# A change to a kernel

A Trainium2 kernel in raw Bass. Each change is traced through the code before it is run; then its result is given, and at the end why.

## The inputs

From the reference program:

~~~python
kernel_name = 'mk_gnn_resnorm_d1_gnn_r32_a475a3'
~~~

The reference program's inputs, by name, type and shape:

~~~text
x: float32 [3125, 128]
src: int32 [53125]
dst: int32 [53125]
edge_attr_64: float32 [53125, 64]
L0_gnn_eps: float32 [3]
L0_gnn_edge_W: float32 [3, 64, 128]
L0_gnn_edge_b: float32 [3, 128]
L0_gnn_W1: float32 [3, 128, 128]
L0_gnn_b1: float32 [3, 128]
L0_gnn_bn_g: float32 [3, 128]
L0_gnn_bn_b: float32 [3, 128]
L0_gnn_bn_mean: float32 [3, 128]
L0_gnn_bn_var: float32 [3, 128]
L0_gnn_W2: float32 [3, 128, 128]
L0_gnn_b2: float32 [3, 128]
L0_gnn_ln_g: float32 [128]
L0_gnn_ln_b: float32 [128]
~~~

## The kernel

This version passes the check below. Parts that the changes do not touch are left out, as marked.

~~~python
import concourse.bass as bass
from concourse import mybir
from contextlib import ExitStack
NODES, FEAT, EDGE_FEAT, LAYERS, EDGES = 3125, 128, 64, 3, 53125
EPS = 1e-5
P = 128
BANK_COLS = 512
QUAD = 4
BLOCK_QUADS = 4
BLOCK_TILES = QUAD * BLOCK_QUADS
BLOCK_EDGES = BLOCK_TILES * P
BODIES = -(-EDGES // (2 * BLOCK_EDGES))
BLOCKS = 2 * BODIES
EDGE_TILES = BLOCKS * BLOCK_TILES
# ... lines 15 to 18 left out
NODE_TILE = -(-NODES // BLOCKS)
NODE_TILES = BLOCKS
NODES_PAD = NODE_TILES * NODE_TILE
SORT_WINDOW = 144
WINDOW = 64
OVERLAP = BANK_COLS - NODE_TILE
GROUP = BANK_COLS // FEAT
GROUPS = -(-NODE_TILES // GROUP)
GROUP_COLS = GROUP * NODE_TILE
B2_PARTS = 3
VECS = 6
SLICES = 25
SLICE = NODES // SLICES
HALF = BLOCK_TILES // 2
FIRST = (0, 1, 2, 3, 5, 6, 8, 9, 11, 13, 14, 16, 17, 19, 21, 22)
SPAN = (3, 3, 4, 5, 4, 5, 4, 5, 5, 4, 5, 4, 5, 4, 3, 3)
SPANS = max(SPAN)
RUNS = (((0, 8), (0, 8), (0, 8), (2, 8), (3, 8)), ((8, 16), (8, 16), (8, 16), (8, 14), (8, 13)))
PAIRS_OF = [sum(b - a for a, b in runs) for runs in RUNS]
PAIRS = max(PAIRS_OF)
CHUNKS = ((0, 8), (8, 14), (14, SLICES))
CHUNK_OF_QUAD = (0, 1, 2, 2)
MIDDLE = 1562
SRT_COLS = LAYERS * FEAT + 2
HOT_COLS = QUAD * (SORT_WINDOW + WINDOW) // 2
# ... lines 44 to 49 stand in the diff
RANK_GROUPS = ((0, 3), (3, 8), (8, BODIES))
RANKS_FROM = {1: 1, 14: 2}
RANK_STEPS = 7
SPLIT_FROM = 32
ATTR_SLOTS = 3
SCAN_PAD = 16
C_MASK, C_FIRST, C_LOW, C_HIGH = 0, 256, 256 + SORT_TILES, 256 + SORT_TILES + SLICES
C_BASE, C_NODE = C_HIGH + SLICES, C_HIGH + SLICES + BODIES
C_COLS = C_NODE + SPANS
def node(l, t):
    return l * NODE_TILES + t + 1
def pair_at(t, k):
    runs = RUNS[t // HALF]
    return sum(b - a for a, b in runs[:k]) + t - runs[k][0]
def constants():
    import numpy as np
    c = np.zeros((P, C_COLS), np.float32)
    c[:, C_MASK:C_MASK + 256] = np.tril(np.ones((BLOCK_TILES, BLOCK_TILES)), -1).reshape(1, -1)
    c[:, C_FIRST:C_FIRST + SORT_TILES] = np.tile(np.array(FIRST) + MIDDLE, BODIES)
    for s in range(SLICES):
# ... lines 70 to 75 left out
def build(nc, x, attr, src, dst, dst_first, tabs, edge_w, edge_b, vecs, w1, w2, b2, ln_g, ln_b, tables, srt, ep, relrow, kept, hotrow, out):
# ... lines 77 to 79 left out
    NT = NODE_TILE
    with ExitStack() as ctx:
# ... lines 82 to 92 left out
        z_sum = sb("z_sum", [P, (NODE_TILES - 1) * NT + BANK_COLS])
# ... lines 94 to 99 left out
        zT_all = z_sum[:, 0:NODES_PAD]
# ... lines 101 to 117 left out
        zeros_b = sb("zeros_b", [1, BANK_COLS], bf16)
# ... lines 119 to 128 left out
        iota_i = first_use(BANK_COLS, i32)
        iota_f = sb("iota_f", [P, BANK_COLS])
# ... lines 131 to 143 left out
        bank_i = first_use(BLOCKS * (BLOCK_QUADS + 1), i32).rearrange("p (b k) -> p b k", b=BLOCKS)
        bank_f = first_use(BLOCKS * (BLOCK_QUADS + 1)).rearrange("p (b k) -> p b k", b=BLOCKS)
# ... lines 146 to 150 left out
        meta_u = z_sum[:, 0:2 * SORT_TILES].rearrange("p (c d) -> p c d", d=2)
# ... lines 152 to 158 left out
        relc = z_sum[:, (NODE_TILES - 1) * NT + BANK_COLS - 2 * P:]
# ... lines 160 to 164 left out
        hot_s = sb("hot_s", [P, 2, QUAD * SORT_WINDOW])
        hot_p = sb("hot_p", [P, 2, QUAD * WINDOW], bf16)
# ... lines 167 to 172 left out
        hot_g = [words.bitcast(f8).rearrange("p (h e) -> p h e", h=2) for words in
                 (early_words[:, hots_words:hots_words + hot_words], region[:, 0:hot_words])]
        later = early_words[:, hots_words + hot_words:]
        last_p = later[:, 0:2 * QUAD * FEAT].rearrange("p (h e) -> p h e", h=2)
        def node_buffer(n):
            at = hot_words + n * TAIL * FEAT
            return region[:, at:at + TAIL * FEAT].rearrange("p (h d) -> p h d", h=TAIL)
        x_first = later[0:NT, 2 * QUAD * FEAT:2 * QUAD * FEAT + 4 * FEAT].rearrange("p (s h d) -> p s h d", s=2, h=2)
        x_eps, norm = node_buffer(0)[0:NT], node_buffer(1)[0:NT]
        zT, hT = node_buffer(2)[:, :, 0:NT], node_buffer(3)[:, :, 0:NT]
        attr_x = sb("attr_x", [P, ATTR_SLOTS, QUAD * P])
        rest_p = attr_x[:, 0:2, :]
        stage_p = terms[:, 0:6, :].rearrange("p (h k) e -> p h (k e)", h=2)
        one_s = xr[:, 0:SORT_TILES * SLICES // 2].bitcast(bf16).rearrange("p (c s) -> p c s", s=SLICES)
        scan = [words[:, 0:BODIES * (SCAN_PAD + SLICES)].rearrange("p (g s) -> p g s", s=SCAN_PAD + SLICES)
                for words in (region, xr[:, SORT_TILES * SLICES // 2:])]
        scratch = z_sum[:, 2 * SORT_TILES:]
        g_pre, g_msgs, g_attr = terms[:, 0:2, :], terms[:, 2:4, :], terms[:, 4:8, :]
        src_t = sb("src_t", [P, BLOCK_QUADS, QUAD], i32)
        onehot_all = region[:, 0:GROUP_COLS]
# ... lines 193 to 204 stand in the diff
            return bank(h)[:, second * P:second * P + NT]
        def tail_y(h):
            return ps[0:NT, h * BANK_COLS + 2 * P:h * BANK_COLS + 2 * P + FEAT]
        def x_part(part, s):
            words = xr if part == 1 else xs
            return words[0:SLICE, :].bitcast(bf16)[:, 2 * s * FEAT + (part < 2):2 * (s + 1) * FEAT:2]
        def even_blocks(columns):
            return columns.rearrange("p (j two t) -> p j two t", two=2, t=BLOCK_TILES)[:, :, 0, :]
        def odd_blocks(columns):
            return columns.rearrange("p (j two t) -> p j two t", two=2, t=BLOCK_TILES)[:, :, 1, :]
        x_loaded = sem("x_loaded")
        xs_loaded = [sem(f"xs_loaded{n}") for n in range(len(CHUNKS))]
        xin_loaded = sem("xin_loaded")
        src_loaded = sem("src_loaded")
        edges_loaded = sem("edges_loaded")
        wf_loaded = sem("wf_loaded")
        weights_loaded = sem("weights_loaded")
        attr_loaded = [sem(f"attr_loaded{n}") for n in range(ATTR_SLOTS)]
        ident_zero = sem("ident_zero")
        iota_made = sem("iota_made")
# ... lines 225 to 242 left out
        relT_filled = sem("relT_filled")
        relT_ready = sem("relT_ready")
# ... lines 245 to 269 left out
        flushed = sem("flushed")
        z_summed = sem("z_summed")
        w1_ready = sem("w1_ready")
        x_eps_ready = sem("x_eps_ready")
        xT_ready = sem("xT_ready")
# ... lines 275 to 332 left out
        def _(sp):
# ... lines 334 to 360 left out
            def store_rel(piece):
                tiles = min(SORT_TILES - piece * P, P)
                sp.wait_ge(relT_ready, piece + 1)
# ... lines 364 to 485 left out
            with sp.Else():
# ... lines 487 to 489 left out
                for slot in range(ATTR_SLOTS):
                    sp.wait_ge(attr_loaded[slot], 16)
                with sp.Fori(0, LAYERS) as l:
                    with sp.Fori(0, BLOCKS) as b:
                        for k in range(BLOCK_QUADS):
                            wait_alone(sp, "sp", gg_taken, l * QUADS + b * BLOCK_QUADS + (k + 1))
                            sp.dma_start(g_attr[0:EDGE_FEAT, k, :],
                                         attr[bass.ds(b * EDGE_FEAT, EDGE_FEAT), k * QUAD * P:(k + 1) * QUAD * P]
                                         ).then_inc(gg_loaded[k], 16)
                            sp.dma_start(src_t[:, k, :], src[:, bass.ds(b * BLOCK_TILES + k * QUAD, QUAD)]
                                         ).then_inc(gg_loaded[k], 16)
                for g, ts in enumerate(groups()):
                    sp.wait_ge(out_ready, g + 1)
                    sp.dma_start(out[ts.start * NT:ts.stop * NT, :].rearrange("(t p) d -> p t d", p=NT),
                                 result[:, ts, :]).then_inc(out_stored, 16)
                sp.wait_ge(out_stored, 16 * GROUPS)
        @block.gpsimd
        def _(pool):
            nc.gpsimd.iota(iota_i[:, :], pattern=[[1, BANK_COLS]], base=0, channel_multiplier=0).then_inc(iota_made, 1)
# ... lines 509 to 516 stand in the diff
            nc.gpsimd.affine_select(out=ident[:, :], in_=ident[:, :], compare_op=ALU.not_equal, fill=1.0,
                                    base=0, pattern=[[-1, P]], channel_multiplier=1).then_inc(iota_made, 1)
            def gather(l, source, j, q):
                for t in range(QUAD):
                    c = (2 * j + 1) * BLOCK_TILES + q * QUAD + t
                    pool.indirect_dma_start(
                        rows[:, q, t * FEAT:(t + 1) * FEAT], None, source,
                        bass.IndirectOffsetOnAxis(ap=src_i[:, c:c + 1], axis=0),
                    ).then_inc(gathered[q], 16)
            pool.wait_ge(src_loaded, 16)
            for q in range(BLOCK_QUADS):
                gather(0, x, 0, q)
            pool.wait_ge(flag_ready, 1)
            general = pool.value_load(flag[0:1, 0:1])
            with pool.If(general == 0):
                for j in range(BODIES):
                    for n, (a, _) in enumerate(RANK_GROUPS):
                        if j == a:
                            pool.wait_ge(pos_ready, n + 1)
                    for q in range(BLOCK_QUADS):
# ... lines 537 to 551 left out
            with pool.Else():
                for q in range(BLOCK_QUADS):
                    pool.wait_ge(gathered[q], 16 * QUAD)
                for l, source in enumerate([x] + tables):
                    if l >= 1:
                        pool.wait_ge(table_ready, 16 * l)
                    with pool.Fori(0, BLOCKS) as b:
                        for k in range(BLOCK_QUADS):
                            wait_alone(pool, "pool", gg_loaded[k], (b + (1 + l * BLOCKS)) * 32)
# ... lines 561 to 566 left out
        def _(act):
# ... lines 568 to 582 left out
            def staged(j, q):
# ... lines 584 to 589 left out
                for half in range(2):
                    tiles = slice(2 * half, 2 * half + 2)
                    act.wait_ge(es_filled, half_of(n, half))
                    nc.scalar.activation(stage_s[:, q, tiles, 0:LAYERS * FEAT],
                                         ps[:, 0:QUAD * BANK_COLS].rearrange("p (t c) -> p t c", t=QUAD)
# ... lines 595 to 602 left out
            def widen(l, j, q):
# ... lines 604 to 606 left out
                nc.scalar.activation(hot_s[:, q % 2, :], packed[:, 0:QUAD * SORT_WINDOW], ACT.Copy).then_inc(hs_ready, 1)
                wait_alone(act, "act", p_done, l * LAYER_QUADS + j * BLOCK_QUADS + (q + BLOCK_QUADS - 1))
                nc.scalar.activation(hot_p[:, q % 2, :], packed[:, QUAD * SORT_WINDOW:], ACT.Copy).then_inc(hp_ready, 1)
# ... lines 610 to 682 left out
            with act.If(general == 0):
                for j in range(BODIES):
                    if j == REL_BODY:
                        act.wait_ge(relT_filled, 1)
                        nc.scalar.activation(relT[:, 0, :], rel_cols(3), ACT.Copy).then_inc(relT_ready, 1)
                    for q in range(BLOCK_QUADS):
                        staged(j, q)
                def layer(l, final):
# ... lines 691 to 696 left out
                    else:
                        with act.Fori(0, 2) as j:
                            body(l, j, False)
                        with act.Fori(2, BODIES - 1) as j:
# ... lines 701 to 723 left out
            with act.Else():
# ... lines 725 to 727 left out
                with act.Fori(0, LAYERS) as l:
# ... lines 729 to 731 left out
                    with act.Fori(0, BLOCKS) as b:
# ... lines 733 to 738 left out
                    for g, ts in enumerate(groups()):
                        n = (ts.stop - ts.start) * NT
                        ins = nc.scalar.activation(zT_all[:, g * GROUP_COLS:g * GROUP_COLS + n], bank(g, n), ACT.Copy)
                    ins.then_inc(g_step, 1)
                    wait_alone(act, "act", g_step, step + 2)
                    for g, ts in enumerate(groups()):
                        n = (ts.stop - ts.start) * NT
                        ins = nc.scalar.activation(hT_all[:, g * GROUP_COLS:g * GROUP_COLS + n], bank(g, n), ACT.Relu,
# ... lines 747 to 757 left out
                    act.sem_inc(g_step, 1)
                for g, ts in enumerate(groups()):
                    act.wait_ge(last_var, g + 1)
                    nc.scalar.activation(std[:, ts], mean_var[:, ts, 1], ACT.Sqrt, bias=eps_col[0:NT, :]).then_inc(last_std, 1)
        @block.vector
        def _(dve):
            done = [0]
            def step(ins):
                done[0] += 1
                ins.then_inc(dve_step, 1)
                dve.wait_ge(dve_step, done[0])
            nc.vector.memset(eps_col[:, :], EPS).then_inc(eps_ready, 1)
            nc.vector.memset(ones[:, :], 1.0)
            nc.vector.memset(zeros_b[:, :], 0.0)
            nc.vector.memset(b2_split[:, :, :], 0.0)
            step(nc.vector.memset(ones_b[:, :], 1.0))
            for semaphore, value in ((es_taken, 2), (ep_taken, 2), (ep_stored[0], 16), (ep_stored[1], 16),
                                     (g_filled, BLOCK_QUADS), (s_added, BLOCK_QUADS), (s_done, BLOCK_QUADS),
                                     (p_done, BLOCK_QUADS), (gg_taken, BLOCK_QUADS), (g_used, 1)):
                dve.sem_inc(semaphore, value)
# ... lines 778 to 784 stand in the diff
            step(nc.vector.tensor_copy(sources.rearrange("p (j t) -> p j t", t=BLOCK_TILES), even_blocks(src_i[:, :])))
            nc.vector.tensor_scalar(tri[:, :], iota_f[:, 0:P], part_f[:, :], None, ALU.is_gt)
            step(nc.vector.tensor_scalar(bucket[:, :], sources, 1.0 / SLICES, -0.48, ALU.mult, ALU.add))
            step(nc.vector.tensor_scalar(bucket[:, :], bucket[:, :], MAGIC, None, ALU.add))
            step(nc.vector.tensor_scalar(bucket[:, :], bucket[:, :], MAGIC, None, ALU.subtract))
            step(nc.vector.scalar_tensor_tensor(bucket[:, :], bucket[:, :], -float(SLICES), sources, ALU.mult, ALU.add))
            some_slices = [P, BODIES, QUAD, SLICES]
            for q in range(BLOCK_QUADS):
                tiles = slice(q * QUAD, (q + 1) * QUAD)
                nc.vector.tensor_tensor(
                    one_s.rearrange("p (g t) s -> p g t s", t=BLOCK_TILES)[:, :, tiles, :],
                    iota_f[:, 0:SLICES].unsqueeze(1).unsqueeze(1).to_broadcast(some_slices),
                    bucket[:, :].rearrange("p (g t) -> p g t", t=BLOCK_TILES)[:, :, tiles].unsqueeze(3)
                    .to_broadcast(some_slices), ALU.is_equal).then_inc(one_ready, 1)
            dve.wait_ge(edges_loaded, 48)
            nc.vector.tensor_copy(dst_f[:, :], dst_i[:, :])
            step(nc.vector.tensor_copy(first_f[:, :], first_i[:, :]))
            nc.vector.tensor_tensor(dst_rel[:, :], dst_f[:, :], first_f[:, :], ALU.subtract)
            step(nc.vector.tensor_tensor(col_f[:, :], first_f[:, 0:EDGE_TILES:QUAD], base_i[:, :], ALU.add))
            cols_by_block = col_f[:, :].rearrange("p (j two k) -> p j two k", two=2, k=BLOCK_QUADS)
# ... lines 805 to 811 left out
            def same(a, b, part):
# ... lines 813 to 822 left out
                else:
                    step(nc.vector.tensor_reduce(rank[:, a * BLOCK_TILES:b * BLOCK_TILES],
                                                 scratch[:, 0:n * 256].rearrange("p (c u) -> p c u", u=BLOCK_TILES),
                                                 AX.X, ALU.add))
            def places(a, b, part):
# ... lines 828 to 835 left out
                elif part == 1:
                    step(nc.vector.tensor_reduce(pos_f[:, columns], picked.rearrange("p (c s) -> p c s", s=SLICES),
                                                 AX.X, ALU.add))
                elif part == 2:
                    step(nc.vector.tensor_tensor(pos_f[:, columns], pos_f[:, columns], rank[:, columns], ALU.add))
# ... lines 841 to 843 left out
            step(nc.vector.tensor_copy(scan[0][:, :, SCAN_PAD + 1:], bank(1, BODIES * SLICES)
                                       .rearrange("p (g s) -> p g s", s=SLICES)[:, :, 0:SLICES - 1]))
            for n in range(5):
                of, to, back = scan[n % 2], scan[1 - n % 2], SCAN_PAD - 2 ** n
                step(nc.vector.tensor_tensor(to[:, :, SCAN_PAD:], of[:, :, SCAN_PAD:], of[:, :, back:back + SLICES], ALU.add))
            counted = scan[1][:, :, SCAN_PAD:]
            nc.vector.tensor_tensor(starts[:, :, :], bank(0, BODIES * SLICES).rearrange("p (g s) -> p g s", s=SLICES),
                                    tab[:, C_BASE:C_BASE + BODIES].unsqueeze(2).to_broadcast([P, BODIES, SLICES]), ALU.add)
# ... lines 852 to 858 left out
            for n, (limit, compare) in enumerate((
                    (SORT_WINDOW, ALU.is_ge), (WINDOW, ALU.is_ge), (0, ALU.is_lt), (BANK_COLS - SORT_WINDOW, ALU.is_gt),
                    (BANK_COLS - WINDOW, ALU.is_gt), (0, ALU.is_lt), (0, ALU.is_lt), (0, ALU.is_gt))):
                ins = nc.vector.tensor_scalar(misfits[:, n:n + 1], ends[:, n:n + 1], float(limit), None, compare)
            step(ins)
            nc.vector.tensor_reduce(misfit[:, :], misfits[:, :], AX.X, ALU.add).then_inc(misfit_ready, 1)
            step(nc.vector.tensor_tensor(starts[:, :, :], starts[:, :, :], counted, ALU.add))
            dve.wait_ge(misfit_sum, 1)
            nc.vector.tensor_copy(flag[:, :], ps[0:1, 2 * BANK_COLS:2 * BANK_COLS + 1]).then_inc(flag_ready, 1)
            dve.wait_ge(flag_ready, 1)
            general = dve.value_load(flag[0:1, 0:1])
            def columns_of_windows():
                step(nc.vector.tensor_copy(bank_f[:, :, :], bank_i[:, :, :]))
                step(nc.vector.tensor_tensor(bank_f[:, :, 0:BLOCK_QUADS], bank_f[:, :, 0:BLOCK_QUADS],
                                             col_f[:, :].rearrange("p (b k) -> p b k", k=BLOCK_QUADS), ALU.add))
# ... lines 874 to 876 left out
            def normalisation():
# ... lines 878 to 883 left out
                step(nc.vector.tensor_tensor(bn_bias[:, :], bn_bias[:, :], vec[:, :, 2], ALU.add))
                step(nc.vector.tensor_scalar(eps1[:, :], vec[:, :, 5], 1.0, None, ALU.add))
            def bias_part(n):
                left = b2_rows if n == 0 else b2_rest
                step(nc.vector.tensor_copy(b2_part[:, :, :], left[:, :, :]))
                step(nc.vector.scalar_tensor_tensor(b2_split[:, :, :], b2_part[:, :, :], ident[0:B2_PARTS, n:n + 1],
                                                    b2_split[:, :, :], ALU.mult, ALU.add))
                step(nc.vector.tensor_tensor(b2_rest[:, :, :], left[:, :, :], b2_part[:, :, :], ALU.subtract))
            def staged(n):
                shape = [P, 2, LAYERS, FEAT]
                dve.wait_ge(ep_stored[n % 2], 16 * (n // 2 + 1))
                for half in range(2):
                    tiles = slice(2 * half, 2 * half + 2)
                    dve.wait_ge(ep_filled, half_of(n, half))
                    nc.vector.tensor_tensor(
                        stage_p[:, n % 2, :].rearrange("p (l t d) -> p t l d", l=LAYERS, t=QUAD)[:, tiles],
                        ps[:, BLOCK_QUADS * BANK_COLS:8 * BANK_COLS].rearrange("p (t c) -> p t c", t=QUAD)
                        [:, tiles, 0:LAYERS * FEAT].rearrange("p t (l d) -> p t l d", l=LAYERS),
                        eb_all[:, :, :].unsqueeze(1).to_broadcast(shape), ALU.add).then_inc(ep_taken, 1)
            def hots_of(g, first=0, stop=BLOCK_QUADS):
# ... lines 904 to 907 left out
                for at, window, relative in (
                        (0, SORT_WINDOW, meta_s[:, g * BLOCK_TILES:(g + 1) * BLOCK_TILES, 1]),
                        (QUAD * SORT_WINDOW, WINDOW,
# ... lines 911 to 926 left out
            def split_x(l, chunks=range(len(CHUNKS)), steps=range(3)):
# ... lines 928 to 930 left out
                def biased(n):
# ... lines 932 to 935 left out
                    nc.vector.tensor_tensor(blocks, blocks, eb_all[0:SLICE, bass.ds(l, 1), :].to_broadcast(shape),
                                            ALU.add).then_inc(x_biased, 1)
# ... lines 938 to 975 left out
            def add_s(l, j, q):
                dve.wait_ge(es_loaded[q], (l * BODIES + (j + 1)) * 16)
                dve.wait_ge(g_filled, quad(l, j, q) + (BLOCK_QUADS + 1))
                nc.vector.tensor_tensor(terms[:, q, :], bank(q), terms[:, q, :], ALU.add).then_inc(s_added, 1)
            def add_p(l, j, q):
                mine = terms[:, BLOCK_QUADS + q, :]
                dve.wait_ge(epl_loaded[q], (l * BODIES + (j + 1)) * 16)
                dve.wait_ge(gathered[q], (l * BODIES + (j + 1)) * (16 * QUAD))
                nc.vector.tensor_tensor(mine, rows[:, q, :], mine, ALU.add).then_inc(p_added, 1)
            def parts(l, j, q):
                at = quad(l, j, q)
                whole, left, last = terms[:, BLOCK_QUADS + q, :], rest_p[:, q % 2, :], last_p[:, q % 2, :]
                n = QUAD * FEAT
                dve.wait_ge(p_relu, at + 1)
                dve.wait_ge(p_done, at + (BLOCK_QUADS - 1))
                nc.vector.tensor_tensor(left, whole, high(whole, n), ALU.subtract).then_inc(p_rest, 1)
                dve.wait_ge(p_rest, at + 1)
                nc.vector.tensor_tensor(last, left, high(left, n), ALU.subtract).then_inc(p_parts, 1)
            def flush(l, j, h, first=False):
                s = j * 2 + h
                if not first:
# ... lines 997 to 1010 stand in the diff
                nc.vector.tensor_tensor(zT[:, h, :], zh(h, 0), z_sum[:, bass.ds((t + 1) * NT, NT)],
                                        ALU.add).then_inc(z_ready, 1)
            def node_stats(l, t, h, upto, y=y_cols):
                dve.wait_ge(y_ready, node(l, upto))
                nc.vector.bn_stats(stats[:, h, :], y(h)).then_inc(stats_ready, 1)
                wait_alone(dve, "dve", stats_ready, node(l, t))
                nc.vector.bn_aggr(mean_var[:, h, :], stats[:, h, :]).then_inc(var_ready, 1)
            def node_norm(l, t, h, upto, y=y_cols):
                dve.wait_ge(std_ready, node(l, t))
                nc.vector.reciprocal(rstd[:, h:h + 1], std[:, h:h + 1]).then_inc(rstd_ready, 1)
                dve.wait_ge(var_ready, node(l, t))
                nc.vector.scalar_tensor_tensor(norm[:, h, :], y(h), mean_var[:, h, 0:1], g_rows[0:NT, :],
                                               ALU.subtract, ALU.mult).then_inc(rstd_ready, 1)
                dve.wait_ge(rstd_ready, node(l, t) * 2)
                nc.vector.scalar_tensor_tensor(norm[:, h, :], norm[:, h, :], rstd[:, h:h + 1], b_rows[0:NT, :],
                                               ALU.mult, ALU.add).then_inc(norm_ready, 1)
            def final_sum(t, h, loaded, slot):
                dve.wait_ge(x_first_loaded[slot], loaded)
                dve.wait_ge(norm_ready, node(LAYERS - 1, t))
                nc.vector.scalar_tensor_tensor(one(x_cur, t), norm[:, h, :], 0.0, x_first[:, slot, h % 2, :],
                                               ALU.max, ALU.add).then_inc(fin_added, 1)
                dve.wait_ge(fin_added, t + 1)
                nc.vector.bn_stats(stats[:, TAIL + h, :], one(x_cur, t)).then_inc(fin_stats, 1)
                dve.wait_ge(fin_stats, t + 1)
                nc.vector.bn_aggr(mean_var[:, TAIL + h, :], stats[:, TAIL + h, :]).then_inc(fin_var, 1)
            def final_norm(t, h):
                dve.wait_ge(fin_std, t + 1)
                nc.vector.reciprocal(rstd[:, TAIL + h:TAIL + h + 1], std[:, TAIL + h:TAIL + h + 1]).then_inc(fin_rstd, 1)
                dve.wait_ge(fin_rstd, t + 1)
                dve.wait_ge(fin_var, t + 1)
                nc.vector.tensor_scalar(one(x_cur, t), one(x_cur, t), mean_var[:, TAIL + h, 0:1],
# ... lines 1042 to 1053 stand in the diff
                        add_p(l, j + 1, 0)
# ... lines 1055 to 1066 stand in the diff
                turn(1)
                if nodes:
                    node_sum(l, *a, b[0])
                    node_sum(l, *b, b[0])
                if builds and not last:
                    build_hots(j + 1, 0, 2, SPANS - 1)
                if builds and j < 2:
                    hots_of(BODIES - 2 + j)
                if builds and j == 1:
                    turn_rel(1)
                turn(2)
                if builds and not last:
                    build_hots(j + 1, 1, 0, 2)
                turn(3)
                if nodes:
                    node_stats(l, *a, b[0])
                    node_stats(l, *b, b[0])
                if builds and not last:
                    build_hots(j + 1, 1, 2, SPANS - 1)
                if nodes:
# ... lines 1087 to 1093 left out
            with dve.If(general == 0):
# ... lines 1095 to 1099 left out
                for n in range(LAYER_QUADS):
# ... lines 1101 to 1104 left out
                        elif start + 3 <= n < start + RANK_STEPS:
                            places(*RANK_GROUPS[group], n - start - 3)
                    if n == 8:
                        columns_of_windows()
                        normalisation()
                    if 9 <= n < 9 + B2_PARTS:
                        bias_part(n - 9)
                    g, piece = divmod(n - 2 - 2 * BLOCK_QUADS, BLOCK_QUADS)
                    if g >= 0 and piece < 3:
                        hots_of(g, (0, 1, 3)[piece], (1, 3, 4)[piece])
                        if (g + 1) * BLOCK_TILES == P and piece == 0:
                            turn_rel(0)
                    if SPLIT_FROM <= n < SPLIT_FROM + 3 * len(CHUNKS):
                        split_x(0, [(n - SPLIT_FROM) // 3], [(n - SPLIT_FROM) % 3])
                    if n == 46:
                        build_hots(0, 0, 0, 2)
                    if n == 47:
                        build_hots(0, 0, 2)
                    if n == 49:
                        build_hots(0, 1, 0, 2)
# ... lines 1125 to 1132 stand in the diff
                    first = NODE_TILES - TAIL
                    node_sum(l, first, 0, first, True, tail_zh)
                    flush(l, BODIES - 1, 0)
                    node_sum(l, first + 1, 1, first + 1, True, tail_zh)
                    flush(l, BODIES - 1, 1)
                    for h in range(2, TAIL):
                        node_sum(l, first + h, h, first + h, True, tail_zh)
                    def summed(h):
                        if final:
                            j = BODIES + h // 2
                            final_sum(first + h, h, 16 * (j // 2), j % 2)
                    if final:
                        for h in range(2):
                            final_norm(first - 2 + h, h)
                    node_stats(l, first, 0, first, tail_y)
                    for h in range(1, TAIL):
                        node_stats(l, first + h, h, first + h, tail_y)
                        node_norm(l, first + h - 1, h - 1, None, tail_y)
                        summed(h - 1)
                    node_norm(l, first + TAIL - 1, TAIL - 1, None, tail_y)
                    summed(TAIL - 1)
                    if final:
                        for h in range(TAIL):
                            final_norm(first + h, h)
                add_s(0, 0, 0)
                add_p(0, 0, 0)
                for j in range(BODIES):
                    body(0, j, "first" if j == 1 else j > 1, j > 1, True, last=j == BODIES - 1)
                nodes_at_end(0)
                for l in range(1, LAYERS):
                    split_x(l)
                    add_s(l, 0, 0)
                    add_p(l, 0, 0)
# ... lines 1166 to 1172 stand in the diff
                    else:
                        for j in range(2, BODIES):
                            body(l, j, True, True, False, last=j == BODIES - 1, final="first" if j == 2 else "later",
                                 visit=(j % 2, 16 * (j // 2)))
                        nodes_at_end(l, True)
            with dve.Else():
                done[0] = before_branch
                columns_of_windows()
                normalisation()
                for n in range(B2_PARTS):
                    bias_part(n)
                dve.sem_inc(tables_ready, 1)
                with dve.Fori(0, LAYERS) as l:
                    with dve.Fori(0, BLOCKS) as b:
                        for k in range(BLOCK_QUADS):
                            q = l * QUADS + b * BLOCK_QUADS + k
                            dve.wait_ge(gg_filled, q + 1)
                            dve.wait_ge(gg_rows[k], (l * BLOCKS + (b + 1)) * (16 * QUAD))
                            nc.vector.tensor_tensor(g_pre[:, k % 2, :], bank(7), rows[:, k, :],
                                                    ALU.add).then_inc(gg_taken, 1)
                            for j in range(QUAD):
                                for g in range(GROUPS):
                                    dve.wait_ge(g_used, (q * QUAD + j) * GROUPS + (g + 1))
                                    nc.vector.tensor_scalar(
                                        onehot_all, iota_f[:, 0:GROUP_COLS], float(g * GROUP_COLS),
                                        dst_f[:, bass.ds(b * BLOCK_TILES + (k * QUAD + j), 1)],
                                        ALU.add, ALU.is_equal).then_inc(g_hot, 1)
                    at = l * 6
                    dve.wait_ge(g_step, at + 4)
                    for g, ts in enumerate(groups()):
                        for t in range(ts.start, ts.stop):
                            c = g * BANK_COLS + (t - ts.start) * FEAT
                            ins = nc.vector.bn_stats(stats[:, t, :], ps[0:NT, c:c + FEAT])
# ... lines 1206 to 1212 left out
                    for g, ts in enumerate(groups()):
                        for t in range(ts.start, ts.stop):
                            c = g * BANK_COLS + (t - ts.start) * FEAT
                            ins = nc.vector.scalar_tensor_tensor(
                                result[:, t, :], ps[0:NT, c:c + FEAT], mean_var[:, t, 0:1], g_rows[0:NT, :],
# ... lines 1218 to 1221 left out
                    for t in range(NODE_TILES):
                        ins = nc.vector.scalar_tensor_tensor(
                            result[:, t, :], result[:, t, :], rstd[:, t:t + 1], b_rows[0:NT, :], ALU.mult, ALU.add)
# ... lines 1225 to 1232 left out
                def last_stats(ts):
                    ending(nc.vector.tensor_tensor(x_in[:, ts, :], x_in[:, ts, :], x_cur[:, ts, :], ALU.add))
# ... lines 1235 to 1253 left out
        def _(pe):
            for t in range(BLOCK_TILES):
                if t % QUAD == 0:
                    pe.wait_ge(one_ready, t // QUAD + 1)
                for b, weights in enumerate((tri, ones_b)):
                    ins = nc.tensor.matmul(bank(b, BODIES * SLICES).rearrange("p (g s) -> p g s", s=SLICES), weights[:, :],
# ... lines 1260 to 1263 left out
            nc.tensor.matmul(ps[0:1, 2 * BANK_COLS:2 * BANK_COLS + 1], misfit[:, :], ones[:, :], start=True,
# ... lines 1265 to 1267 left out
            def staged(j, q):
# ... lines 1269 to 1271 left out
                for half in range(2):
                    pe.wait_ge(es_taken, half_of(n, half))
                    pe.wait_ge(ep_taken, half_of(n, half))
                    for t in range(2 * half, 2 * half + 2):
                        cut = slice(t * P, (t + 1) * P)
                        of_s = nc.tensor.matmul(bank(t, width), attr_x[0:EDGE_FEAT, slot, cut], wf[0:EDGE_FEAT, :],
                                                start=True, stop=True, skip_group_check=True)
                        of_p = nc.tensor.matmul(bank(BLOCK_QUADS + t, width), attr_x[EDGE_FEAT:P, slot, cut],
                                                wf[EDGE_FEAT:P, :], start=True, stop=True, skip_group_check=True)
                    of_s.then_inc(es_filled, 1)
                    of_p.then_inc(ep_filled, 1)
            def gather(l, j, q):
                v, h = l * BODIES + j, q // 2
                pe.wait_ge(hot_here[v % 2][h], (v // 2 + 1) * 16)
                if j == 0:
                    pe.wait_ge(x_split, l * len(CHUNKS) + CHUNK_OF_QUAD[q] + 1)
                pe.wait_ge(s_added, v * BLOCK_QUADS + q + 1)
                for t in range(q * QUAD, (q + 1) * QUAD):
                    c = (t % QUAD) * FEAT
                    for k in range(SPAN[t]):
                        at = pair_at(t, k) * P
                        for part in range(3):
                            ins = nc.tensor.matmul(bank(q)[:, c:c + FEAT], hot_g[v % 2][0:SLICE, h, at:at + P],
                                                   x_part(part, FIRST[t] + k), start=k == 0 and part == 0,
# ... lines 1296 to 1302 stand in the diff
                pe.wait_ge(s_relu, v * BLOCK_QUADS + q + 1)
                for t in range(QUAD):
                    ins = nc.tensor.matmul(ps[:, bass.ds(col, SORT_WINDOW)], terms[:, q, t * FEAT:(t + 1) * FEAT],
                                           hot_s[:, q % 2, t * SORT_WINDOW:(t + 1) * SORT_WINDOW], start=False, stop=False,
                                           skip_group_check=True)
                ins.then_inc(s_done, 1)
            def scatter_p(l, j, q, col):
                v = l * BODIES + j
                pe.wait_ge(hp_ready, v * BLOCK_QUADS + q + 1)
                pe.wait_ge(p_parts, v * BLOCK_QUADS + q + 1)
                whole, left, last = terms[:, BLOCK_QUADS + q, :], rest_p[:, q % 2, :], last_p[:, q % 2, :]
                for t in range(QUAD):
                    for part in (high(whole, QUAD * FEAT), high(left, QUAD * FEAT), high(last, QUAD * FEAT)):
                        ins = nc.tensor.matmul(ps[:, bass.ds(col, WINDOW)], part[:, t * FEAT:(t + 1) * FEAT],
                                               hot_p[:, q % 2, t * WINDOW:(t + 1) * WINDOW], start=False, stop=False,
                                               skip_group_check=True)
                ins.then_inc(p_done, 1)
            def transposed(l, t, h, zh=zh_cols):
                pe.wait_ge(x_eps_ready, node(l, t))
                nc.tensor.matmul(zh(h, 0), x_eps[:, h, :], ident[0:NT, 0:NT],
                                 start=True, stop=True, skip_group_check=True).then_inc(xT_ready, 1)
            def hidden(l, t, h, upto, zh=zh_cols):
                pe.wait_ge(w1_ready, l + 1)
                pe.wait_ge(z_ready, node(l, upto))
                nc.tensor.matmul(zh(h, 1), w1_cur[:, :], zT[:, h, :],
                                 start=True, stop=True, skip_group_check=True).then_inc(h_ready, 1)
            def output(l, t, h, upto, y=y_cols):
                pe.wait_ge(hT_ready, node(l, upto))
                nc.tensor.matmul(y(h), ones_b[0:B2_PARTS, 0:NT], b2_split[:, l, :], start=True, stop=False,
                                 skip_group_check=True)
                nc.tensor.matmul(y(h), hT[:, h, :], w2_all[:, l, :],
                                 start=False, stop=True, skip_group_check=True).then_inc(y_ready, 1)
            def turn_rel(piece, b):
                pe.wait_ge(relc_ready, piece + 1)
                nc.tensor.matmul(rel_cols(b), relc[:, piece * P:(piece + 1) * P], ident[:, :], start=True, stop=True,
                                 skip_group_check=True).then_inc(relT_filled, 1)
            def body(l, j):
                nodes, last = j >= 2, j == BODIES - 1
                a, b = (j * 2 - 4, 0), (j * 2 - 3, 1)
                first = NODE_TILES - TAIL
                def column(k):
# ... lines 1344 to 1350 stand in the diff
                scatter_s(l, j, 0, col)
                if nodes:
                    transposed(l, *a)
                    transposed(l, *b)
                cleared(l, j * 2 + 1)
                scatter_p(l, j, 0, column(1))
                gather(l, j, 3)
                if nodes:
                    hidden(l, *a, b[0])
                    hidden(l, *b, b[0])
                scatter_s(l, j, 1, col)
                scatter_p(l, j, 1, column(2))
                if not last:
                    gather(l, j + 1, 0)
                if l == 0 and j == 2:
                    pe.wait_ge(relT_ready, 2)
                if nodes:
                    output(l, *a, b[0])
                    output(l, *b, b[0])
                scatter_s(l, j, 2, col)
                scatter_p(l, j, 2, column(3))
                if not last:
                    gather(l, j + 1, 1)
                else:
                    pe.wait_ge(s_added, (l + 1) * LAYER_QUADS + BLOCK_QUADS)
                    for h in range(TAIL):
                        transposed(l, first + h, h, tail_zh)
                scatter_s(l, j, 3, col)
                scatter_p(l, j, 3, column(4))
                if l == 0 and j == 1:
                    turn_rel(1, 7)
                if last:
                    for h in range(TAIL):
                        hidden(l, first + h, h, first + h, tail_zh)
                    for h in range(TAIL):
                        output(l, first + h, h, first + h, tail_y)
            with pe.If(general == 0):
                pe.wait_ge(wf_loaded, 16)
                for j in range(BODIES):
                    if j == REL_BODY:
                        pe.wait_ge(es_taken, half_of(REL_BODY * BLOCK_QUADS, 1))
                        turn_rel(0, 3)
                        pe.wait_ge(relT_ready, 1)
# ... lines 1394 to 1404 left out
            with pe.Else():
                pe.wait_ge(tables_ready, 1)
                with pe.Fori(0, LAYERS) as l:
                    pe.wait_ge(x_eps_ready, l + 1)
                    for g, ts in enumerate(groups()):
                        for t in range(ts.start, ts.stop):
                            c = g * BANK_COLS + (t - ts.start) * NT
                            nc.tensor.matmul(ps[:, c:c + NT], result[:, t, :], ident[0:NT, 0:NT],
                                             start=t == ts.start, stop=False, skip_group_check=True)
                    with pe.Fori(0, BLOCKS) as b:
                        for k in range(BLOCK_QUADS):
                            q = l * QUADS + b * BLOCK_QUADS + k
                            pe.wait_ge(gg_loaded[k], (l * BLOCKS + (b + 1)) * 32)
                            wait_alone(pe, "pe", gg_taken, q + BLOCK_QUADS)
                            for j in range(QUAD):
                                nc.tensor.matmul(bank(7)[:, j * FEAT:(j + 1) * FEAT], ones_b[0:B2_PARTS, :],
                                                 b2_split[:, bass.ds(l + LAYERS, 1), :].rearrange("p a d -> p (a d)"),
                                                 start=True, stop=False, skip_group_check=True)
                                ins = nc.tensor.matmul(bank(7)[:, j * FEAT:(j + 1) * FEAT],
# ... lines 1424 to 1427 left out
                            for j in range(QUAD):
                                for g in range(GROUPS):
                                    pe.wait_ge(g_hot, (q * QUAD + j) * GROUPS + (g + 1))
                                    nc.tensor.matmul(bank(g, GROUP_COLS), g_msgs[:, k % 2, j * FEAT:(j + 1) * FEAT],
# ... lines 1432 to 1438 left out
                    for g, ts in enumerate(groups()):
                        n = (ts.stop - ts.start) * NT
                        ins = nc.tensor.matmul(bank(g, n), w1_cur[:, :], zT_all[:, g * GROUP_COLS:g * GROUP_COLS + n],
# ... lines 1442 to 1444 left out
                    for g, ts in enumerate(groups()):
                        n = ts.stop - ts.start
                        nc.tensor.matmul(ps[0:NT, g * BANK_COLS:g * BANK_COLS + n * FEAT], ones_b[0:B2_PARTS, 0:NT],
                                         b2_split[:, bass.ds(l, 1), :].to_broadcast([B2_PARTS, n, FEAT]),
                                         start=True, stop=False, skip_group_check=True)
                        for t in range(ts.start, ts.stop):
                            c = g * BANK_COLS + (t - ts.start) * FEAT
                            ins = nc.tensor.matmul(ps[0:NT, c:c + FEAT], hT_all[:, t * NT:(t + 1) * NT], one(w2_all, l),
                                                   start=False, stop=t == ts.stop - 1, skip_group_check=True)
                    ins.then_inc(g_step, 1)
def kernel(**inputs):
# ... lines 1456 to 1468 left out
    first = dst[:, 0].reshape(BODIES, 2, BLOCK_TILES).copy()
    first[:, 0, :] = first[:, 0, 0:1]
    first[:, 1, :] = np.repeat(first[:, 1, ::QUAD], QUAD, axis=1)
    first = first.reshape(-1)
# ... lines 1473 to 1475 left out
    arrays = {
        "x": pad(inputs["x"], NODES_PAD),
        "attr": attr.reshape(BLOCKS, BLOCK_TILES * P, EDGE_FEAT).transpose(0, 2, 1).reshape(-1, BLOCK_TILES * P),
# ... lines 1479 to 1506 left out
~~~

## The check

Each version is built for the chip and then run in the instruction-level simulator with its race detector on. The run must end, and the outputs must be finite and agree with the reference within bounds. A version can fail by a data race, a semaphore race, a deadlock, NaN or inf, wrong values, a read of memory that it has not written, or a refusal by the build. The simulator fills memory that was never written with NaN and refuses most reads of bytes that still belong to an earlier tile.

## Change 1, to the kernel above

~~~diff
--- before.py
+++ after.py
@@ -44,6 +44,7 @@
 EARLY_NODES = 20
 TABLE_ROWS = ((0, 96), (96, 112), (112, SLICE))
 TAIL = 4
+Z_BANKS = 3
 REL_BODY = 10
 VISITS = LAYERS * BODIES
 MAGIC = 12582912.0
@@ -193,12 +194,12 @@
         ps = ctx.enter_context(nc.psum_tensor("ps", [P, 8 * BANK_COLS], f32))
         def bank(b, n=BANK_COLS):
             return ps[:, b * BANK_COLS:b * BANK_COLS + n]
-        def z_bank(h):
-            return bank(BLOCK_QUADS + h)
+        def z_bank(b):
+            return bank(BLOCK_QUADS + b % Z_BANKS)
         def zh_cols(h, second):
-            return bank(6)[:, second * 256 + h * P:second * 256 + h * P + NT]
+            return bank(7)[:, h * P:h * P + NT]
         def y_cols(h):
-            return ps[0:NT, 7 * BANK_COLS + h * FEAT:7 * BANK_COLS + (h + 1) * FEAT]
+            return ps[0:NT, 7 * BANK_COLS + (2 + h) * FEAT:7 * BANK_COLS + (3 + h) * FEAT]
         def rel_cols(b):
             return bank(b)[:, BANK_COLS - P:]
         def tail_zh(h, second):
@@ -509,8 +510,11 @@
             nc.gpsimd.iota(part_i[:, :], pattern=[[0, 1]], base=0, channel_multiplier=1).then_inc(iota_made, 1)
             nc.gpsimd.iota(base_i[:, :], pattern=[[-NT, BLOCKS], [0, BLOCK_QUADS]], base=NT,
                            channel_multiplier=0).then_inc(iota_made, 1)
-            nc.gpsimd.iota(bank_i[:, :, :].rearrange("p (i h) k -> p i h k", h=2),
-                           pattern=[[0, BODIES], [BANK_COLS, 2], [0, BLOCK_QUADS + 1]],
+            whole = BLOCKS // Z_BANKS * Z_BANKS
+            nc.gpsimd.iota(bank_i[:, 0:whole, :].rearrange("p (i h) k -> p i h k", h=Z_BANKS),
+                           pattern=[[0, whole // Z_BANKS], [BANK_COLS, Z_BANKS], [0, BLOCK_QUADS + 1]],
+                           base=BLOCK_QUADS * BANK_COLS, channel_multiplier=0).then_inc(iota_made, 1)
+            nc.gpsimd.iota(bank_i[:, whole:, :], pattern=[[BANK_COLS, BLOCKS - whole], [0, BLOCK_QUADS + 1]],
                            base=BLOCK_QUADS * BANK_COLS, channel_multiplier=0).then_inc(iota_made, 1)
             nc.gpsimd.memset(ident[:, :], 0.0).then_inc(ident_zero, 1)
             pool.wait_ge(ident_zero, 1)
@@ -778,7 +782,7 @@
             for words in scan:
                 nc.vector.memset(words[:, :, 0:SCAN_PAD + 1], 0.0)
             dve.wait_ge(src_loaded, 16)
-            dve.wait_ge(iota_made, 5)
+            dve.wait_ge(iota_made, 6)
             sources = meta_u[:, :, 0]
             nc.vector.tensor_copy(part_f[:, :], part_i[:, :])
             nc.vector.tensor_copy(iota_f[:, :], iota_i[:, :])
@@ -997,14 +1001,14 @@
                     dve.wait_ge(z_summed, l * BLOCKS + s)
                 dve.wait_ge((s_done, p_done)[h], quad(l, j, BLOCK_QUADS) + BLOCK_QUADS)
                 if first:
-                    nc.vector.tensor_copy(z_sum[:, 0:BANK_COLS], z_bank(h)).then_inc(z_summed, 1)
+                    nc.vector.tensor_copy(z_sum[:, 0:BANK_COLS], z_bank(s)).then_inc(z_summed, 1)
                 else:
                     nc.vector.tensor_tensor(z_sum[:, bass.ds(s * NT, OVERLAP)], z_sum[:, bass.ds(s * NT, OVERLAP)],
-                                            z_bank(h)[:, 0:OVERLAP], ALU.add)
+                                            z_bank(s)[:, 0:OVERLAP], ALU.add)
                     nc.vector.tensor_copy(z_sum[:, bass.ds(s * NT + OVERLAP, NT)],
-                                          z_bank(h)[:, OVERLAP:]).then_inc(z_summed, 1)
+                                          z_bank(s)[:, OVERLAP:]).then_inc(z_summed, 1)
                 dve.wait_ge(z_summed, l * BLOCKS + (s + 1))
-                nc.vector.memset(z_bank(h), 0.0).then_inc(flushed, 1)
+                nc.vector.memset(z_bank(s), 0.0).then_inc(flushed, 1)
             def node_sum(l, t, h, upto, tail=False, zh=zh_cols):
                 dve.wait_ge(z_summed, l * BLOCKS + (min(t + 2, BLOCKS) if tail else t + 2))
                 dve.wait_ge(xT_ready, node(l, upto))
@@ -1042,12 +1046,14 @@
                                         rstd[:, TAIL + h:TAIL + h + 1], ALU.subtract, ALU.mult).then_inc(fin_ready, 1)
             def body(l, j, flushes, nodes, builds, last=False, final=None, visit=None):
                 a, b = (j * 2 - 4, 0), (j * 2 - 3, 1)
-                def turn(q):
+                def turn(q, freed=None):
                     if q < BLOCK_QUADS - 1:
                         add_s(l, j, q + 1)
                     elif not last:
                         add_s(l, j + 1, 0)
                     parts(l, j, q)
+                    if freed:
+                        flush(l, j - 1, 0, first=freed == "first")
                     if q < BLOCK_QUADS - 1:
                         add_p(l, j, q + 1)
                     elif not last:
@@ -1055,12 +1061,11 @@
                 if builds and j == 2:
                     dve.wait_ge(relT_filled, 2)
                     nc.vector.tensor_copy(relT[0:SORT_TILES - P, 1, :], rel_cols(7)[0:SORT_TILES - P]).then_inc(relT_ready, 1)
-                turn(0)
+                turn(0, flushes)
                 if final == "later":
                     final_norm(j * 2 - 6, 0)
                     final_norm(j * 2 - 5, 1)
                 if flushes:
-                    flush(l, j - 1, 0, first=flushes == "first")
                     flush(l, j - 1, 1)
                 if builds and not last:
                     build_hots(j + 1, 0, 0, 2)
@@ -1125,8 +1130,8 @@
                     if n == 51:
                         build_hots(0, 1, 2)
                 dve.wait_ge(ep_taken, half_of(LAYER_QUADS, 1))
-                for h in range(2):
-                    nc.vector.memset(z_bank(h), 0.0).then_inc(flushed, 1)
+                for b in range(Z_BANKS):
+                    nc.vector.memset(z_bank(b), 0.0).then_inc(flushed, 1)
                 hots_of(BODIES - 3, 3)
                 dve.sem_inc(tables_ready, 1)
                 def nodes_at_end(l, final=False):
@@ -1166,7 +1171,7 @@
                     body(l, 0, False, False, False)
                     body(l, 1, "first", False, False)
                     if l < LAYERS - 1:
-                        with dve.Fori(2, BODIES - 1) as j:
+                        for j in range(2, BODIES - 1):
                             body(l, j, True, True, False)
                         body(l, BODIES - 1, True, True, False, last=True)
                         nodes_at_end(l)
@@ -1296,7 +1301,7 @@
                                                    stop=k == SPAN[t] - 1 and part == 2, skip_group_check=True)
                 ins.then_inc(g_filled, 1)
             def cleared(l, b):
-                pe.wait_ge(flushed, l * BLOCKS + b + 1)
+                pe.wait_ge(flushed, l * BLOCKS + (b + 1 if l == 0 or b >= Z_BANKS else Z_BANKS))
             def scatter_s(l, j, q, col):
                 v = l * BODIES + j
                 pe.wait_ge(hs_ready, v * BLOCK_QUADS + q + 1)
@@ -1344,7 +1349,7 @@
                     return nc.values_load_multi_w_load_instructions(
                         col_i[0:1, j, k:k + 1],
                         engines=[mybir.EngineType.PE], min_val=0,
-                        max_val=(BLOCK_QUADS + 2) * BANK_COLS - (WINDOW if k else SORT_WINDOW))[1][0]
+                        max_val=(BLOCK_QUADS + Z_BANKS) * BANK_COLS - (WINDOW if k else SORT_WINDOW))[1][0]
                 gather(l, j, 2)
                 cleared(l, j * 2)
                 col = column(0)
~~~

### Trace

1. The diff in order.
   - `Z_BANKS = 3` is new.
   - `z_bank(b)` becomes PSUM bank 4 + b % 3. `zh_cols` moves from bank 6 to bank 7, columns h*128 to h*128+120, and ignores `second`. `y_cols` moves within bank 7 to columns 256–511.
   - One iota over `bank_i` becomes two; the `iota_made` wait goes from 5 to 6.
   - `flush` indexes banks by block s.
   - `turn` gains `freed`, which places the h=0 flush inside `turn(0)`.
   - Three initial memsets increment `flushed`.
   - The middle DVE loop over j becomes a Python range.
   - `cleared` has new thresholds; `max_val` of the column register grows.

2. Sizes. 53125 / 4096 rounds up to BODIES = 13, so BLOCKS = 26, NODE_TILE = 121 and OVERLAP = 391. `whole` = 24. The first iota covers 8 × 3 × 5 entries, the second blocks 24 and 25 with bases 2048 and 2560, banks 4 and 5. 24 % 3 = 0 and 25 % 3 = 1, which matches `z_bank(s)`. All 26 × 5 entries are written.

3. `iota_made`: iota_i, part_i, base_i, two for bank_i and the affine_select make 6. The DVE wait asks for 6, so all have finished before bank_i and ident are used there.

4. Does the column register stay in range? Its largest legal start is 7*512 − 64 or 7*512 − 144, so a window ends inside bank 6. Bank 6 is cleared by the third initial memset after `ep_taken`, the wait that ends the staging reads of banks 4–7.

5. `cleared`, run by hand.
   - Layer 0 starts with flushed = 3. Blocks 0, 1, 2 ask for 1, 2, 3.
   - Block 3 asks for 4, which is the flush of block 0, the former user of bank 4. Block 25 asks for 26, that is 3 + 23 flushes, through block 22, whose bank is 4 + 1; 25 % 3 = 1 as well.
   - Layer 1 starts after 26 flushes, value 29. Blocks 0–2 ask for 26 + 3 = 29, so every last user (blocks 24, 25, 23) is cleared. Block 3 asks for 30, the flush of layer 1's block 0.
   The counts are exact.

6. Can the moved flush deadlock? In DVE body j, `flush(l, j-1, 0)` waits for `s_done` of all four quads of j−1. PE reaches `scatter_s(l, j-1, 3)` in its own body j−1, with terms added by DVE before. PE's `cleared(l, 2j+1)` needs value 2j+2, the flush of block 2j−2 in DVE `turn(0)`, which waits only on earlier PE work. `cleared(l, 2j)` needs block 2j−3, flushed in DVE body j−1. No cycle appears.

7. The unrolled loop: `z_bank(s)` needs a Python s, and `body(l, j, ...)` now gets integers for j = 2..11 and 12. On PE, `hot_g[v % 2]` indexes a Python list, so l and j are integers there and the condition in `cleared` is a plain Boolean.

8. Does `hidden` overwriting the transpose lose data? Both target bank 7 at h*128. `hidden` waits `z_ready` at `node(l, b[0])`, incremented by DVE only after `node_sum` has read both `zh(h, 0)`. For j = 2 that is node(0,1) = 2, both sums. `output` then waits for both `hT_ready` increments before writing y in the same bank. Within one body bank 7 is handed over in sequence.

9. Across other uses of bank 7: `rel_cols(7)` is bank 7, columns 384–511. PE fills it at the end of body (0,1) with `turn_rel(1, 7)`. DVE reads it at the start of body (0,2): `dve.wait_ge(relT_filled, 2)` then `tensor_copy(relT[0:SORT_TILES - P, 1, :], rel_cols(7)[...]).then_inc(relT_ready, 1)`. PE's guard, `pe.wait_ge(relT_ready, 2)`, stands just before `output` in body (0,2). In the former layout only `output` wrote bank 7 there. Now `transposed(l, *a)` and `transposed(l, *b)` write columns 0–120 and 128–248 of bank 7 right after `scatter_s(l, j, 0, col)`, well before the guard; `hidden` does too.

10. Does another wait put those transposes after the DVE copy? For j = 2, v = 2:
   - `gather(0,2,2)` needs s_added 11: seeded 4 plus seven adds, the last being `add_s(0,1,2)` in DVE body 1.
   - `cleared(0,4)` needs flushed 5, reached in DVE body 1.
   - `scatter_s(0,2,0)` needs s_relu 9; its source `add_s(0,2,0)` is in `turn(3)` of DVE body 1.
   - The hot matrices of visit 2, their last run apart, are built in DVE body 1 by `build_hots(j + 1, ...)`.
   - `x_eps_ready` 1 is raised in lines left out; no printed line ties it to DVE body 2.
   Every printed chain ends before the copy. `cleared(0,5)`, needing flushed 6 from DVE body 2's `turn(0)`, would order it, but follows the transposes in PE order.

11. Do disjoint columns help? The Trainium skill's PSUM page states that TensorE writing and VectorE reading one bank and quadrant at once collide whichever columns are touched, and asks for guarding by bank × quadrant. The copy reads partitions 0–79; the transposes write all 128. The quadrants meet.

12. A second place of the same kind: `node_norm` reads `y_cols` in bank 7 after `std_ready`, following `node_stats` late in the DVE body. The body's call itself is in left-out lines. The next body's `transposed` writes bank 7; its `cleared(l, 2j)` and s_relu requirements come from flush and `turn(3)`, earlier than a norm placed there. `z_ready`, which orders `hidden` and `output` after DVE's earlier reads, does not guard `transposed`. Only the unseen producer of `x_eps_ready` could supply the order.

13. The tail uses `tail_zh` and `tail_y` in banks 0–3, untouched by the new layout, and `rel_cols(3)` keeps its own wait. Values and counts hold throughout.

14. Weighing: bank arithmetic, flush thresholds and loop unrolling come out right. The exposed access is the transpose into bank 7 against DVE's relT copy, and likewise against late y reads. On the printed lines nothing orders them; an unseen ACT or pool order behind `x_eps_ready` might. The forecast is a PSUM bank race, with some room for a pass.

Verdict before the run: it fails with a data race (chance of passing: 36 in 100).

### Result

The version failed with a data race.

~~~text
PsumBankConflict: PSUM bank conflict (core 0): PE WRITE(ps) and the earlier DVE READ(ps) both use PSUM bank 7, partitions 0-31, and nothing orders them: the earlier instruction is DVE instruction #347 and engine PE is only synchronized with DVE instructions through #346.
Prior Instruction I-7645 : DVE TensorCopy wait:S[relT_filled]>=2 out=[dt.float16@relT_set+128:[[256, 80], [1, 128]]] in=[dt.float32@ps_set+3968:[[4096, 80], [1, 128]]]  update:S[relT_ready]++1
Current Instruction I-13869 :  PE Matmult wait:S[x_eps_ready]>=1 out=[dt.float32@ps_set+3584:[[4096, 128], [1, 121]]] in=[dt.float32@ident_set:[[128, 121], [1, 121]], dt.float32@region_set+2240:[[6176, 121], [1, 128]]] start_tensor_calc=True stop_tensor_calc=True tile_size=(128, 128) tile_position=(0, 0)  update:S[xT_ready]++1
~~~

## Trying a fix

Steps 9 to 11 found this: PE's transpose into bank 7 against DVE #347, with PE synchronized only through #346. PE needs DVE's relT copy before either transpose. Moving `cleared(l, j * 2 + 1)` up supplies that, and also covers step 12's likely late y reads, which `relT_ready` alone would miss.

~~~diff
--- before.py
+++ after.py
@@ -1355,8 +1355,8 @@
                 col = column(0)
                 scatter_s(l, j, 0, col)
+                cleared(l, j * 2 + 1)
                 if nodes:
                     transposed(l, *a)
                     transposed(l, *b)
-                cleared(l, j * 2 + 1)
                 scatter_p(l, j, 0, column(1))
                 gather(l, j, 3)
~~~

For j >= 2 the moved wait needs the flush of block 2j-2 in DVE's `turn(0)`. That flush follows the relT copy and all of DVE body j-1, so both kinds of bank 7 read are over. The flush needs only scatters of body j-1, so no printed cycle arises. No count changes. The risk left is an ACT order in left-out lines that waits for `xT_ready` early, or another bank 7 access that the first fault hid. Chance of passing: 84 in 100.

The patched version passed the check.

The pass confirms the order between the relT copy and the transposes; the patched version was not run on a chip. The fault is cured, with more order than the reported pair needs: the copy stands only in body 2 of layer 0, ahead of `turn(0)`, while the moved wait holds the transposes of every body from 2 on, in every layer, until the flush inside `turn(0)` is done. The late y reads are a guess at left-out lines. "The flush needs only scatters of body j-1" is false: `z_summed` and the waits of `turn(0)` precede it.

## Why change 1 failed

The deciding rule, in the Trainium skill's PSUM page, is bank × quadrant, not address. In the old layout the transposes and `hidden` wrote bank 6 and only `output` wrote bank 7 there, so the `relT_ready` wait in front of `output` was early enough. On a chip, overlap in time raises `PSUM_COLLISION` and the reader mostly gets wrong data, here `relT` (not run).

The trace in hindsight. The forecast was right, and by the real cause. Step 9 decided it by finding the late `relT_ready` guard, step 10 by showing that no printed chain reaches the copy, and step 11 by applying bank × quadrant: 80 partitions read against 128 written. The "Only" in step 12 goes further than the printed lines, since the producers of `s_relu` and `hot_here` are left out as well. Step 6's "waits only on earlier PE work" is also too narrow: before that flush, DVE waits for DMA loads (`es_loaded`), for `p_relu` and for its own `z_summed`.

Steps 10, 12 and 14 left open whether the unprinted producer of `x_eps_ready` gives an order. For the copy the message settles it: that wait does not bring PE past the copy. Step 12's second suspicion, late `y_cols` reads against the next body's transposes, rested on left-out lines and stays open: the patched version orders those reads too, so its pass does not tell whether an order was missing. Step 8's hand-over also leans on unprinted ACT waits.

To carry over. When a PSUM scratch view moves into a bank that another user holds for a while, recheck where the wait guarding that user stands: that wait, or another that gives the same order, must precede another engine's first new write to a quadrant of the bank that the user touches, even at disjoint columns.
